# A change to a kernel

A Trainium2 kernel in raw Bass. Each change is traced through the code before it is run; then its result is given, and at the end why.

## The inputs

The reference program's inputs, by name, type and shape:

~~~text
L0_attn_hidden_states: float32 [2, 1024, 128]
L0_attn_in_proj_w: float32 [512, 128]
L0_attn_conv_w: float32 [256, 4]
L0_attn_conv_b: float32 [256]
L0_attn_out_proj_w: float32 [128, 256]
L0_attn_log_dt: float32 [256]
L0_attn_A_re: float32 [256, 16]
L0_attn_A_im: float32 [256, 16]
L0_attn_C_re: float32 [256, 16]
L0_attn_C_im: float32 [256, 16]
L0_attn_D_skip: float32 [256]
L0_ffn_wqkv: float32 [2, 128, 1536]
L0_ffn_q_scale: float32 [2, 64]
L0_ffn_k_scale: float32 [2, 64]
L0_ffn_wo: float32 [2, 512, 128]
L0_ffn_ln_g: float32 [2, 128]
L0_ffn_ln_b: float32 [2, 128]
L0_ffn_w1: float32 [2, 128, 682]
L0_ffn_b1: float32 [2, 682]
L0_ffn_w2: float32 [2, 341, 128]
L0_ffn_b2: float32 [2, 128]
~~~

## The kernel

This version passes the check below. Parts that the changes do not touch are left out, as marked.

~~~python
from contextlib import ExitStack
import numpy as np
import concourse.bass as bass
from concourse import mybir
F32 = mybir.dt.float32
BF16 = mybir.dt.bfloat16
ALU = mybir.AluOpType
ACT = mybir.ActivationFunctionType
AX = mybir.AxisListType
P = 128
B, N = 2, 1024
T = B * N
TILES = T // P
SEQ_TILES = N // P
CHUNK = 512
CHUNKS = T // CHUNK
D = 128
H, DH = 8, 64
INNER = H * DH
WIN = 64
DEPTH = 2
HID = D * 4 * 2 // 3
HB = [(f, min(P, HID - f)) for f in range(0, HID, P)]
FB = len(HB)
EPS = 1e-5
MASKED = -1e38
PAD = 3
ROW = PAD + N
RUN = DEPTH * TILES
LCHUNKS = DEPTH * CHUNKS
HB_ORDER = (0, 2, 1)
LAST_STEP = 4 * (LCHUNKS - 1) + 10
NORMS = CHUNKS + LCHUNKS + CHUNKS
C_ID, C_CEN, C_ONE, C_W = 0, P, 2 * P, 2 * P + 1
NPAR = 10
INITS = 11
DIN, NS = 2 * D, 16
GC = P // NS
GR = DIN // GC
TV = list(range(16)) + [16 * a for a in range(8)] + [16 * a + 1 for a in range(8)] + [P]
NTV = len(TV)
SEL = 2 * P - GC
POWER_STEPS = 20
AHEAD = 3
TRING = 8
ARENA = 37920
MIX_LOADS = 8
PI_A = 6.28125
PI_B = float(np.float32(np.round((2 * np.pi - PI_A) * 2 ** 20) / 2 ** 20))
PI_C = float(np.float32(2 * np.pi - PI_A - PI_B))
PI_IN = 3.1415925
MAGIC = 1.5 * 2 ** 23
def bc(ap, shape):
    return ap.to_broadcast(list(shape))
def col(c):
    return c // 2 * ROW + PAD + c % 2 * CHUNK
def tok(t):
    return t // SEQ_TILES * ROW + PAD + t % SEQ_TILES * P
def build(nc, ins, kpad, rotd, out):
    with ExitStack() as ctx:
        def sb(name, shape, dt=F32):
            return ctx.enter_context(nc.sbuf_tensor(name, shape, dt))
        def sem(name):
            return ctx.enter_context(nc.semaphore(name))
# ... lines 65 to 74 left out
        xb = sb("xb", [P, B * ROW])
        wo = sb("wo", [P, DEPTH, INNER // P, D])
        w1 = sb("w1", [P, DEPTH, 2 * HID])
        w2 = sb("w2", [P, DEPTH, FB, D])
# ... lines 79 to 93 left out
            def take(*shape):
                nonlocal at
                n = int(np.prod(shape))
                ap = arena[:, at:at + n]
                at += n
                assert at <= end, (at, end)
                names = "abcde"[:len(shape)]
                if len(shape) > 1:
                    ap = ap.rearrange(f"p ({' '.join(names)}) -> p {' '.join(names)}",
                                      **{k: v_ for k, v_ in zip(names, shape)})
                return ap
            return take
        VT_AT = 2 * CHUNK
        GT_AT = VT_AT + 2 * GR * P
        XS_AT = GT_AT + 2 * GR * P
        XT_AT = XS_AT + 2 * T
        WT_AT = XT_AT + DIN * 2 * TILES
# ... lines 111 to 146 left out
        hs = take(T)
        sq = [take(2 * INNER) for _ in range(2)]
        t1 = [take(2 * INNER) for _ in range(2)]
        t2 = [take(2 * INNER) for _ in range(2)]
        qkn = [take(2 * INNER) for _ in range(2)]
        qT = take(4, P)
        prob = take(2, 4, P)
        pT = take(2, 4, P)
        take = carver(XS_AT, XT_AT)
        gel = take(FB, CHUNK)
        hid = take(FB, CHUNK)
        hsh = take(CHUNK)
        y = take(CHUNK)
        raw_c = gel.rearrange("p a b -> p (a b)")[:, 0:SEQ_TILES * 2 * DH].rearrange(
            "p (t a d) -> p t a d", t=SEQ_TILES, a=2)
        raw_s = hid.rearrange("p a b -> p (a b)")[:, 0:SEQ_TILES * 2 * DH].rearrange(
            "p (t a d) -> p t a d", t=SEQ_TILES, a=2)
        raw_m = gel[:, 2, :].rearrange("p (a b) -> p a b", a=4)
        qks = y[:, 0:DEPTH * 2 * DH].rearrange("p (l a d) -> p l a d", l=DEPTH, a=2)
        take = carver(XT_AT, WT_AT)
        rot = take(2, DEPTH, SEQ_TILES, 2, DH)
        rot_a, rot_b = rot[:, 0], rot[:, 1]
        wqkv = take(DEPTH, 3 * INNER)
        oT = take(4, P)
        bank = [ctx.enter_context(nc.psum_tensor(f"bank{i}", [P, CHUNK], F32)) for i in range(8)]
        QB, KB = bank[0], bank[1]
        SC = [bank[2], bank[3]]
        TQ, TK = bank[4], bank[5]
        OB = bank[6]
        OT = bank[7]
        WO = bank[7][:, 0:P]
        UP = [(bank[0], bank[1]), (bank[7], bank[6]), (bank[2], bank[3])]
        s_const = sem("s_const")
        s_rawm = sem("s_rawm")
        s_mask = sem("s_mask")
        s_raw = sem("s_raw")
        s_x = [sem(f"s_x{c}") for c in range(CHUNKS)]
        s_wa = [sem(f"s_wa{l}") for l in range(DEPTH)]
        s_wo_in = [sem(f"s_wo_in{l}") for l in range(DEPTH)]
        s_w1 = sem("s_w1")
        s_w2 = sem("s_w2")
        s_rotl = [sem(f"s_rotl{l}") for l in range(DEPTH)]
        s_rotd = sem("s_rotd")
        s_init = sem("s_init")
        s_b1 = sem("s_b1")
        s_bc = sem("s_bc")
        s_hs = [sem(f"s_hs{c}") for c in range(CHUNKS)]
        s_q = sem("s_q")
        s_k = sem("s_k")
        s_rq = sem("s_rq")
        s_rk = sem("s_rk")
        s_sqq = sem("s_sqq")
        s_sqk = sem("s_sqk")
        s_ss = sem("s_ss")
        s_cl = sem("s_cl")
        s_rn = sem("s_rn")
        s_add = sem("s_add")
        s_qkn = sem("s_qkn")
        s_tq = sem("s_tq")
        s_tk = sem("s_tk")
        s_eq = sem("s_eq")
        s_ek = sem("s_ek")
        s_sc = sem("s_sc")
        s_mx = sem("s_mx")
        s_exp = sem("s_exp")
        s_p0 = sem("s_p0")
        s_p1 = sem("s_p1")
        s_ep0 = sem("s_ep0")
        s_ep1 = sem("s_ep1")
        s_v = sem("s_v")
        s_ev = sem("s_ev")
        s_vm = [sem(f"s_vm{i}") for i in range(3)]
        s_pv = sem("s_pv")
        s_rs = sem("s_rs")
        s_pn = sem("s_pn")
        s_eo = sem("s_eo")
        s_wo = sem("s_wo")
        s_res = sem("s_res")
        s_hsh = sem("s_hsh")
        s_cen = sem("s_cen")
        s_csb = sem("s_csb")
        s_var = sem("s_var")
        s_vare = sem("s_vare")
        s_rstd = sem("s_rstd")
        s_rb = sem("s_rb")
        s_yn = sem("s_yn")
        s_ag = sem("s_ag")
        s_gel = sem("s_gel")
        s_hid = sem("s_hid")
        s_down = sem("s_down")
        s_fin = sem("s_fin")
        s_mac = sem("s_mac")
        s_mc = sem("s_mc")
        s_dt = sem("s_dt")
        s_pw = sem("s_pw")
        s_mag = sem("s_mag")
        s_trig = sem("s_trig")
        s_link = sem("s_link")
        s_g = sem("s_g")
        s_g1 = sem("s_g1")
        s_row = sem("s_row")
        s_rowp = sem("s_rowp")
        s_w = sem("s_w")
        s_nca = sem("s_nca")
        s_plink = sem("s_plink")
        s_vt = sem("s_vt")
        s_ve = sem("s_ve")
        s_kk = sem("s_kk")
        s_kp = sem("s_kp")
        s_kd = sem("s_kd")
        s_toep = [sem(f"s_toep{i}") for i in range(TRING)]
        s_ipk = sem("s_ipk")
        s_in = sem("s_in")
        s_silu = sem("s_silu")
        s_xt = sem("s_xt")
        s_xe = sem("s_xe")
        s_u = sem("s_u")
        s_um = sem("s_um")
        s_ur = sem("s_ur")
        s_r = sem("s_r")
        s_tg = sem("s_tg")
        s_yg = sem("s_yg")
        s_ye = sem("s_ye")
        s_yk = sem("s_yk")
        s_yl = sem("s_yl")
        s_xz = sem("s_xz")
        s_yt = sem("s_yt")
        s_yz = sem("s_yz")
        s_op = sem("s_op")
        s_mix = sem("s_mix")
        s_out = sem("s_out")
        K_SLOT = {(0, 0): 0, (1, 0): 1, (1, 1): 2, (0, 1): 3}
        NMIX = CHUNKS + LCHUNKS
        def xcols(x, c):
            return x[:, col(c):col(c) + CHUNK]
        def main(c):
            return x_main[:, c * CHUNK:(c + 1) * CHUNK]
        def flat(ap):
            return ap.rearrange("p a b -> p (a b)")
        def live(i):
            return 0 <= i < RUN
        def done(i):
            return min(max(i + 1, 0), RUN)
        def norm_center(pe, n, bk, rhs):
            pe.matmul(bk[:, :], center, rhs, start=True, stop=True).then_inc(s_cen, 1)
        def norm_square(act, n, bk, dst):
            act.wait_ge(s_cen, n + 1)
            if n > 1:
                act.wait_ge(s_var, n - 1)
            act.activation(sqf[:, n % 2, :], bk[:, :], ACT.Square)
            act.activation(dst, bk[:, :], ACT.Copy).then_inc(s_csb, 1)
        def norm_var(pe, n, bk):
            pe.wait_ge(s_csb, n + 1)
            for j in range(4):
                last = pe.matmul(bk[:, j:j + 1], sqf[:, n % 2, j * P:(j + 1) * P], ones,
                                 start=True, stop=True, skip_group_check=True)
            last.then_inc(s_var, 1)
        def norm_vare(dve, n, bk):
            dve.wait_ge(s_var, n + 1)
            if n > 3:
                dve.wait_ge(s_rstd, n - 3)
            dve.tensor_scalar(vare[:, n % 4, :], bk[:, 0:4], 1.0 / D, EPS, ALU.mult, ALU.add).then_inc(s_vare, 1)
        def norm_pow(pool, n):
            pool.wait_ge(s_vare, n + 1)
            if n > 3:
                pool.wait_ge(s_rb, n - 3)
            pool.tensor_tensor(rstd[:, n % 4, :], vare[:, n % 4, :], exp_half[:, 0:4], ALU.pow).then_inc(s_rstd, 1)
        def norm_spread(pe, n, bk):
            pe.wait_ge(s_rstd, n + 1)
            for j in range(4):
                last = pe.transpose(bk[:, j * P:(j + 1) * P], bc(rstd[:, n % 4, j:j + 1], (P, P)), ident)
            last.then_inc(s_rb, 1)
        def norm_scale(dve, n, bk, dst):
            dve.wait_ge(s_rb, n + 1)
            dve.wait_ge(s_csb, n + 1)
            dve.tensor_tensor(dst, dst, bk[:, :], ALU.mult).then_inc(s_yn, 1)
        def norm_at(m, k):
            if k in (0, 2, 4):
                c = k // 2 + 1
                return NORMS * m + c, c, None
            if k % 4 == 0 and 8 <= k <= 4 * (LCHUNKS + 1):
                c = k // 4 - 2
                return NORMS * m + CHUNKS + c, None, c
            return None
        def ups_at(k):
            c = (k - 9) // 4
            return c if k % 4 == 1 and 0 <= c < LCHUNKS else None
        def downs_at(k):
            c = (k - 10) // 4
            return c if k % 4 == 2 and 0 <= c < LCHUNKS else None
        def norm_dst(c):
            return y if c is None else xcols(xa, c)
        def macaron_pe(pe, m):
            t0, n0, c0 = RUN * m, NORMS * m, LCHUNKS * m
            def ready(c):
                if m == 0:
                    pe.wait_ge(s_x[c], 16)
                else:
                    pe.wait_ge(s_mix, c + 1)
            def queries_keys(i):
                t, s, l = t0 + i, i % TILES, i // TILES
                if s == 0:
                    pe.wait_ge(s_wa[l], 16 * (m + 1))
                if s % 4 == 0:
                    pe.wait_ge(s_hs[s // 4], 32 * (DEPTH * m + l + 1))
                if m == 1 and i == 0:
                    pe.wait_ge(s_yz, 2 * CHUNKS)
                if t:
                    pe.wait_ge(s_sqq, t)
                c = downs_at(i)
                if c is not None:
                    pe.wait_ge(s_hid, FB * (c0 + c) + 1)
                x = hs[:, s * P:(s + 1) * P]
                pe.matmul(QB[:, :], x, wqkv[:, l, 0:INNER], start=True, stop=True).then_inc(s_q, 1)
                if t:
                    pe.wait_ge(s_sqk, t)
                pe.matmul(KB[:, :], x, wqkv[:, l, INNER:2 * INNER], start=True, stop=True).then_inc(s_k, 1)
            def values(i):
                t, s, l = t0 + i, i % TILES, i // TILES
                if live(i - 1):
                    pe.wait_ge(s_eq, t)
                elif m == 1:
                    pe.wait_ge(s_mix, CHUNKS)
                pe.matmul(TQ[:, :], hs[:, s * P:(s + 1) * P], wqkv[:, l, 2 * INNER:3 * INNER],
                          start=True, stop=True).then_inc(s_v, 1)
            def transposes(i):
                t = t0 + i
                pe.wait_ge(s_qkn, t + 1)
                if live(i - 2):
                    pe.wait_ge(s_ep1, t - 1)
                else:
                    pe.wait_ge(s_ev, t + 1)
                x = qkn[t % 2]
                for j in range(4):
                    last = pe.transpose(TQ[:, j * P:(j + 1) * P], x[:, j * P:(j + 1) * P], ident)
                last.then_inc(s_tq, 1)
                if live(i - 2):
                    pe.wait_ge(s_ep0, t - 1)
                elif live(i - 1):
                    pe.wait_ge(s_ek, t)
                for j in range(4):
                    last = pe.transpose(TK[:, j * P:(j + 1) * P], x[:, INNER + j * P:INNER + (j + 1) * P], ident)
                last.then_inc(s_tk, 1)
            def scores(i, k):
                t, s = t0 + i, i % TILES
                if t:
                    pe.wait_ge(s_exp, t)
                c = downs_at(k)
                if c is not None:
                    pe.wait_ge(s_hid, FB * (c0 + c) + 2)
                first = int(s % SEQ_TILES != 0)
                for w in range(2):
                    for r in range(2):
                        h = slice(DH * r, DH * (r + 1))
                        other = int(w != r)
                        pe.matmul(SC[r][WIN * w:WIN * (w + 1), :], ident_bf[h, h],
                                  bc(masks[h, first, other:other + 1, :], (WIN, 4, P)),
                                  start=True, stop=False, skip_group_check=True)
                pe.wait_ge(s_eq, t + 1)
                pe.wait_ge(s_ek, t + 1)
                p = t % 2
                for hb in range(4):
                    for w in range(2):
                        ka = K_SLOT[(p, 0)]
                        kb = K_SLOT[(p, 1)] if w else K_SLOT[(1 - p, 1)]
                        for r in range(2):
                            last = pe.matmul(
                                SC[r][WIN * w:WIN * (w + 1), hb * P:(hb + 1) * P],
                                qT[DH * r:DH * (r + 1), hb, WIN * w:WIN * (w + 1)],
                                kT[DH * r:DH * (r + 1), hb, ka:kb + 1:kb - ka, :],
                                start=False, stop=True, skip_group_check=True)
                last.then_inc(s_sc, 1)
            def prob_transposes(i):
                t = t0 + i
                pe.wait_ge(s_pn, t + 1)
                if live(i + 1):
                    pe.wait_ge(s_ek, t + 2)
                else:
                    pe.wait_ge(s_ep0, t)
                for j in range(4):
                    last = pe.transpose(TK[:, j * P:(j + 1) * P], prob[:, 0, j, :], ident)
                last.then_inc(s_p0, 1)
                if live(i + 2):
                    pe.wait_ge(s_ev, t + 3)
                elif live(i + 1):
                    pe.wait_ge(s_eq, t + 2)
                else:
                    pe.wait_ge(s_ep1, t)
                for j in range(4):
                    last = pe.transpose(TQ[:, j * P:(j + 1) * P], prob[:, 1, j, :], ident)
                last.then_inc(s_p1, 1)
            def context(i, k):
                t = t0 + i
                pe.wait_ge(s_ep0, t + 1)
                pe.wait_ge(s_ep1, t + 1)
                pe.wait_ge(s_vm[t % 3], 32 * (t // 3 + 1))
                if t:
                    pe.wait_ge(s_eo, t)
                if norm_at(m, k) is not None:
                    pe.wait_ge(s_vare, norm_at(m, k)[0] + 1)
                if norm_at(m, k - 1) is not None:
                    pe.wait_ge(s_yn, norm_at(m, k - 1)[0] + 1)
                if downs_at(k) is not None:
                    pe.wait_ge(s_fin, c0 + downs_at(k) + 1)
                for j in range(4):
                    for r in range(2):
                        h = 2 * j + r
                        for w, vv in ((0, vmix[t % 3]), (1, v[t % 3])):
                            last = pe.matmul(OB[DH * r:DH * (r + 1), j * P + WIN * w:j * P + WIN * (w + 1)],
                                             vv[:, h, :], pT[:, r, j, WIN * w:WIN * (w + 1)],
                                             start=True, stop=True, skip_group_check=True)
                last.then_inc(s_pv, 1)
            def out_project(i, k):
                t, l = t0 + i, i // TILES
                if m == 0 and i % TILES == 0:
                    pe.wait_ge(s_wo_in[l], 16)
                pe.wait_ge(s_eo, t + 1)
                if t:
                    pe.wait_ge(s_res, t)
                if downs_at(k) is not None:
                    pe.wait_ge(s_hid, FB * (c0 + downs_at(k)) + FB)
                if m == 0 and i == 0:
                    pe.wait_ge(s_bc, 1)
                for j in range(4):
                    last = pe.matmul(WO, wo[:, l, j, :], oT[:, j, :], start=(j == 0), stop=(j == 3),
                                     skip_group_check=True)
                last.then_inc(s_wo, 1)
            def center_chunk(k):
                n, outer, c = norm_at(m, k)
                if done(k - 4):
                    pe.wait_ge(s_eo, t0 + done(k - 4))
                if n:
                    pe.wait_ge(s_yn, n)
                if c:
                    pe.wait_ge(s_fin, c0 + c)
                if outer is not None:
                    ready(outer)
                    norm_center(pe, n, OB, main(outer))
                else:
                    pe.wait_ge(s_hsh, 32 * (c0 + c + 1))
                    norm_center(pe, n, OB, hsh)
            def spread_chunk(k):
                n = norm_at(m, k)[0]
                if done(k - 3):
                    pe.wait_ge(s_eo, t0 + done(k - 3))
                pe.wait_ge(s_vare, n + 1)
                norm_spread(pe, n, OB)
            def ups(c, k):
                l = c // CHUNKS
                if c == 0 and m == 0:
                    pe.wait_ge(s_bc, 2)
                    pe.wait_ge(s_w2, 32 * DEPTH)
                pe.wait_ge(s_yn, n0 + CHUNKS + c + 1)
                for f in HB_ORDER:
                    at, w = HB[f]
                    if f == 0:
                        pe.wait_ge(s_sqq, t0 + done(k))
                        pe.wait_ge(s_sqk, t0 + done(k))
                    elif f == 1:
                        pe.wait_ge(s_res, t0 + done(k - 4))
                        pe.wait_ge(s_eo, t0 + done(k - 3))
                    else:
                        pe.wait_ge(s_exp, t0 + done(k - 2))
                    for g in range(2):
                        last = pe.matmul(UP[f][g][0:w, :], w1[:, l, g * HID + at:g * HID + at + w], y,
                                         start=True, stop=True)
                    last.then_inc(s_ag, 1)
            def downs(c):
                l = c // CHUNKS
                pe.wait_ge(s_hid, FB * (c0 + c) + FB)
                for u, f in enumerate(HB_ORDER):
                    w = HB[f][1]
                    last = pe.matmul(OB[:, :], w2[0:w, l, f, :], hid[0:w, f, :], start=(u == 0), stop=(u == FB - 1))
                last.then_inc(s_down, 1)
            def bias_up():
                pe.wait_ge(s_w1, 16 * (DEPTH + 1))
                for l in range(DEPTH):
                    for f, (at, w) in enumerate(HB):
                        for g in range(2):
                            e = (l * 2 + g) * FB + f
                            last = pe.matmul(OT[0:w, e:e + 1], w1[:, l, g * HID + at:g * HID + at + w],
                                             par[:, l, 1:2], start=True, stop=True, skip_group_check=True)
                last.then_inc(s_b1, 1)
            ready(0)
            norm_center(pe, n0, OB, main(0))
            norm_var(pe, n0, OB)
            pe.wait_ge(s_vare, n0 + 1)
            norm_spread(pe, n0, OB)
            for k in range(LAST_STEP + 1):
                if m == 0 and k == 2:
                    pe.wait_ge(s_mask, 1)
                if live(k - 2):
                    transposes(k - 2)
                if live(k):
                    queries_keys(k)
                if norm_at(m, k) is not None:
                    center_chunk(k)
                if norm_at(m, k - 1) is not None:
                    spread_chunk(k - 1)
                if live(k - 1):
                    values(k - 1)
                if live(k - 2):
                    scores(k - 2, k)
                if live(k - 3):
                    prob_transposes(k - 3)
                if downs_at(k) is not None:
                    downs(downs_at(k))
                if norm_at(m, k) is not None:
                    norm_var(pe, norm_at(m, k)[0], OB)
                if m == 0 and k == 3:
                    bias_up()
                if live(k - 4):
                    out_project(k - 4, k)
                if live(k - 3):
                    context(k - 3, k)
                if ups_at(k) is not None:
                    ups(ups_at(k), k)
        def macaron_act(act, m):
            t0, n0, c0 = RUN * m, NORMS * m, LCHUNKS * m
            def query_copy(i):
                t = t0 + i
                act.wait_ge(s_tq, t + 1)
                if t:
                    act.wait_ge(s_sc, t)
                act.activation(qT, TQ[:, :].rearrange("p (j c) -> p j c", j=4), ACT.Copy).then_inc(s_eq, 1)
            def key_copy(i):
                t = t0 + i
                act.wait_ge(s_tk, t + 1)
                a, c = K_SLOT[(t % 2, 0)], K_SLOT[(t % 2, 1)]
                act.activation(kT[:, :, a:c + 1:c - a, :], TK[:, :].rearrange("p (j h c) -> p j h c", j=4, h=2),
                               ACT.Copy).then_inc(s_ek, 1)
            def square(i, bk, at, s_from, s_to):
                t = t0 + i
                act.wait_ge(s_from, t + 1)
                if t > 1:
                    act.wait_ge(s_ss, t - 1)
                act.activation(sq[t % 2][:, at:at + INNER], bk[:, :], ACT.Square).then_inc(s_to, 1)
            def prob_copy(i, r, bk, s_from, s_to):
                t = t0 + i
                act.wait_ge(s_from, t + 1)
                if t and r == 0:
                    act.wait_ge(s_pv, t)
                act.activation(pT[:, r, :, :], bk[:, :].rearrange("p (j c) -> p j c", j=4), ACT.Copy).then_inc(s_to, 1)
            def value_copy(i):
                t = t0 + i
                act.wait_ge(s_v, t + 1)
                if t > 2:
                    act.wait_ge(s_pv, t - 2)
                if t > 1:
                    act.wait_ge(s_vm[(t - 2) % 3], 32 * ((t - 2) // 3 + 1))
                act.activation(v[t % 3][:, :, :], TQ[:, :].rearrange("p (h c) -> p h c", h=H),
                               ACT.Copy).then_inc(s_ev, 1)
            def context_copy(i):
                t = t0 + i
                act.wait_ge(s_pv, t + 1)
                if t:
                    act.wait_ge(s_wo, t)
                act.activation(oT, OB[:, :].rearrange("p (j c) -> p j c", j=4), ACT.Copy).then_inc(s_eo, 1)
            def exponent(i):
                t = t0 + i
                act.wait_ge(s_mx, t + 1)
                if t:
                    act.wait_ge(s_p1, t)
                if t > 1:
                    act.wait_ge(s_rs, t - 1)
                for r in range(2):
                    for j in range(4):
                        last = act.activation(prob[:, r, j, :], SC[r][:, j * P:(j + 1) * P], ACT.Exp,
                                              bias=mx[:, 4 * r + j:4 * r + j + 1],
                                              accum_out=esum[:, t % 2, 4 * r + j:4 * r + j + 1])
                last.then_inc(s_exp, 1)
            def gelus(c):
                l = c // CHUNKS
                if m == 0 and c == 0:
                    act.wait_ge(s_bc, 1)
                for u, f in enumerate(HB_ORDER):
                    w = HB[f][1]
                    act.wait_ge(s_ag, FB * (c0 + c) + u + 1)
                    act.activation(gel[0:w, f, :], UP[f][1][0:w, :], ACT.Gelu,
                                   bias=b1c[0:w, l, 1, f:f + 1]).then_inc(s_gel, 1)
                act.activation(spare[:, 1:2], spare[:, 0:1], ACT.Exp)
            norm_square(act, n0, OB, norm_dst(0))
            for k in range(LAST_STEP + 1):
                if m == 0 and k == 8:
                    act.wait_ge(s_mc, 16 * MIX_LOADS)
                    act.activation(sm[:, 0, :], prm[:, 0, :], ACT.Exp).then_inc(s_dt, 1)
                if live(k - 2):
                    query_copy(k - 2)
                    key_copy(k - 2)
                if live(k):
                    square(k, QB, 0, s_rq, s_sqq)
                if norm_at(m, k) is not None:
                    n, outer, c = norm_at(m, k)
                    norm_square(act, n, OB, norm_dst(outer))
                if live(k - 1):
                    value_copy(k - 1)
                if live(k):
                    square(k, KB, INNER, s_rk, s_sqk)
                if live(k - 3):
                    prob_copy(k - 3, 0, TK, s_p0, s_ep0)
                    prob_copy(k - 3, 1, TQ, s_p1, s_ep1)
                if live(k - 2):
                    exponent(k - 2)
                if live(k - 3):
                    context_copy(k - 3)
                if ups_at(k) is not None:
                    gelus(ups_at(k))
        def macaron_dve(dve, m):
            t0, n0, c0 = RUN * m, NORMS * m, LCHUNKS * m
            def rotate(i, bk, j, s_from, s_to):
                t, s, l = t0 + i, i % TILES, i // TILES
                if m == 0 and j == 0 and s == 0:
                    dve.wait_ge(s_rotl[l], 1)
                if j == 0 and t > 1:
                    dve.wait_ge(s_qkn, t - 1)
                dve.wait_ge(s_from, t + 1)
                ta, tbb = rot_a[:, l, s % SEQ_TILES, j, :], rot_b[:, l, s % SEQ_TILES, j, :]
                src = bk[:, :].rearrange("p (h d) -> p h d", h=H)
                o1 = t1[t % 2][:, j * INNER:(j + 1) * INNER].rearrange("p (h d) -> p h d", h=H)
                o2 = t2[t % 2][:, j * INNER:(j + 1) * INNER].rearrange("p (h d) -> p h d", h=H)
                dve.tensor_tensor(o1, src, bc(ta.unsqueeze(1), (P, H, DH)), ALU.mult)
                dve.tensor_tensor(o2[:, :, 0:32], src[:, :, 32:64], bc(tbb[:, 0:32].unsqueeze(1), (P, H, 32)), ALU.mult)
                dve.tensor_tensor(o2[:, :, 32:64], src[:, :, 0:32], bc(tbb[:, 32:64].unsqueeze(1), (P, H, 32)),
                                  ALU.mult).then_inc(s_to, 1)
            def row_max(i):
                t = t0 + i
                dve.wait_ge(s_sc, t + 1)
                if t:
                    dve.wait_ge(s_exp, t)
                for r in range(2):
                    last = dve.tensor_reduce(mx[:, 4 * r:4 * r + 4], SC[r][:, :].rearrange("p (h d) -> p h d", d=P),
                                             AX.X, ALU.max, negate=True)
                last.then_inc(s_mx, 1)
            def recip(i):
                t = t0 + i
                dve.wait_ge(s_exp, t + 1)
                if t:
                    dve.wait_ge(s_pn, t)
                dve.reciprocal(rsum[:, :], esum[:, t % 2, :]).then_inc(s_rs, 1)
                dve.wait_ge(s_rs, t + 1)
                for r in range(2):
                    last = dve.tensor_tensor(prob[:, r, :, :], prob[:, r, :, :],
                                             bc(rsum[:, 4 * r:4 * r + 4].unsqueeze(2), (P, 4, P)), ALU.mult)
                last.then_inc(s_pn, 1)
            def squares_sum(i):
                t = t0 + i
                dve.wait_ge(s_sqq, t + 1)
                dve.wait_ge(s_sqk, t + 1)
                if t:
                    dve.wait_ge(s_cl, t)
                dve.tensor_reduce(ssum[:, :], sq[t % 2].rearrange("p (h d) -> p h d", d=DH), AX.X,
                                  ALU.add).then_inc(s_ss, 1)
            def clip(i):
                t = t0 + i
                dve.wait_ge(s_ss, t + 1)
                if t > 1:
                    dve.wait_ge(s_rn, t - 1)
                dve.tensor_scalar(smax[:, t % 2, :], ssum[:, :], 1e-24, None, ALU.max).then_inc(s_cl, 1)
            def residual(i):
                t, s = t0 + i, i % TILES
                dve.wait_ge(s_wo, t + 1)
                dve.tensor_tensor(xb[:, tok(s):tok(s) + P], xa[:, tok(s):tok(s) + P], WO, ALU.add).then_inc(s_res, 1)
            def gates(c):
                l = c // CHUNKS
                for u, f in enumerate(HB_ORDER):
                    w = HB[f][1]
                    dve.wait_ge(s_gel, FB * (c0 + c) + u + 1)
                    dve.scalar_tensor_tensor(out=hid[0:w, f, :], in0=UP[f][0][0:w, :], scalar=b1c[0:w, l, 0, f:f + 1],
                                             in1=gel[0:w, f, :], op0=ALU.add, op1=ALU.mult).then_inc(s_hid, 1)
            def finish(c):
                l, q = c // CHUNKS, c % CHUNKS
                dve.wait_ge(s_down, c0 + c + 1)
                dve.scalar_tensor_tensor(out=xcols(xa, q), in0=OB[:, :], scalar=par[:, l, 2:3], in1=xcols(xb, q),
                                         op0=ALU.add, op1=ALU.add).then_inc(s_fin, 1)
                if l == DEPTH - 1:
                    dve.wait_ge(s_fin, c0 + c + 1)
                    dve.scalar_tensor_tensor(out=main(q), in0=xcols(xa, q), scalar=0.5, in1=main(q),
                                             op0=ALU.mult, op1=ALU.add).then_inc(s_mac, 1)
            def fold_norm():
                dve.wait_ge(s_b1, 1)
                for l in range(DEPTH):
                    for w, f in ((HB[0][1], slice(0, FB - 1)), (HB[-1][1], slice(FB - 1, FB))):
                        b = OT[0:w, l * 2 * FB:(l + 1) * 2 * FB].rearrange("p (g f) -> p g f", g=2)
                        last = dve.tensor_tensor(b1c[0:w, l, :, f], b[:, :, f],
                                                 par[0:w, l, 4:4 + 2 * FB].rearrange("p (g f) -> p g f", g=2)[:, :, f],
                                                 ALU.add)
                last.then_inc(s_bc, 1)
                for l in range(DEPTH):
                    last = dve.tensor_scalar(w1[:, l, :], w1[:, l, :], par[:, l, 0:1], None, ALU.mult)
                last.then_inc(s_bc, 1)
            norm_vare(dve, n0, OB)
            norm_scale(dve, n0, OB, norm_dst(0))
            if m == 0:
                rotary(dve, 0)
                dve.wait_ge(s_rawm, 16)
                dve.tensor_copy(ident_bf[:, :], ident)
                dve.tensor_copy(masks.rearrange("p a b c -> p (a b) c"), raw_m).then_inc(s_mask, 1)
            else:
                dve.wait_ge(s_rotd, 32)
            power = 0
            for k in range(LAST_STEP + 1):
                if live(k - 3):
                    recip(k - 3)
                if live(k):
                    rotate(k, QB, 0, s_q, s_rq)
                    rotate(k, KB, 1, s_k, s_rk)
                if norm_at(m, k - 1) is not None:
                    n, outer, c = norm_at(m, k - 1)
                    norm_scale(dve, n, OB, norm_dst(outer))
                if live(k - 2):
                    row_max(k - 2)
                if live(k):
                    squares_sum(k)
                    clip(k)
                if norm_at(m, k) is not None:
                    norm_vare(dve, norm_at(m, k)[0], OB)
                if downs_at(k) is not None:
                    finish(downs_at(k))
                if m == 0 and k == 3:
                    fold_norm()
                if live(k - 4):
                    residual(k - 4)
                if ups_at(k) is not None:
                    gates(ups_at(k))
                elif m == 0 and k >= 8 and power < POWER_STEPS:
                    if power == 0:
                        dve.wait_ge(s_mc, 16 * MIX_LOADS)
                        dve.wait_ge(s_dt, 1)
                    power_step(dve, power)
                    power += 1
        def macaron_pool(pool, m):
            t0, n0 = RUN * m, NORMS * m
            def add_halves(i):
                t = t0 + i
                pool.wait_ge(s_rq, t + 1)
                pool.wait_ge(s_rk, t + 1)
                pool.tensor_tensor(t1[t % 2], t1[t % 2], t2[t % 2], ALU.add).then_inc(s_add, 1)
            def inverse_norm(i):
                t = t0 + i
                pool.wait_ge(s_cl, t + 1)
                if t:
                    pool.wait_ge(s_qkn, t)
                pool.tensor_tensor(rn[:, :], smax[:, t % 2, :], exp_half[:, :], ALU.pow).then_inc(s_rn, 1)
            def scale(i):
                t = t0 + i
                pool.wait_ge(s_rn, t + 1)
                pool.wait_ge(s_add, t + 1)
                if t > 1:
                    pool.wait_ge(s_tk, t - 1)
                pool.tensor_tensor(qkn[t % 2].rearrange("p (h d) -> p h d", d=DH),
                                   t1[t % 2].rearrange("p (h d) -> p h d", d=DH),
                                   bc(rn[:, :].unsqueeze(2), (P, 2 * H, DH)), ALU.mult).then_inc(s_qkn, 1)
            norm_pow(pool, n0)
            if m == 0:
                rotary(pool, 1)
            for k in range(LAST_STEP + 1):
                if live(k):
                    add_halves(k)
                if norm_at(m, k) is not None:
                    norm_pow(pool, norm_at(m, k)[0])
                if live(k):
                    inverse_norm(k)
                    scale(k)
        def macaron_sync(sp, m):
            t0, n0, c0 = RUN * m, NORMS * m, LCHUNKS * m
            def shifted(c):
                at = col(c)
                for half in range(2):
                    rows = slice(half * 64, half * 64 + 64)
                    sp.dma_start(hs[rows, c * CHUNK:(c + 1) * CHUNK],
                                 xa[rows, at - half:at - half + CHUNK]).then_inc(s_hs[c], 16)
            def shifted_norm(c):
                sp.wait_ge(s_res, t0 + 4 * c + 4)
                if c0 + c:
                    sp.wait_ge(s_cen, n0 + CHUNKS + c)
                at = col(c % CHUNKS)
                for half in range(2):
                    rows = slice(half * 64, half * 64 + 64)
                    sp.dma_start(hsh[rows, :], xb[rows, at - half:at - half + CHUNK]).then_inc(s_hsh, 16)
            def mix_values(i):
                t = t0 + i
                sp.wait_ge(s_ev, t + 1)
                if t > 2:
                    sp.wait_ge(s_pv, t - 2)
                sp.dma_start(vmix[t % 3][0:64, :, :], v[t % 3][0:64, :, :]).then_inc(s_vm[t % 3], 16)
                sp.dma_start(vmix[t % 3][64:128, :, :], v[(t + 2) % 3][64:128, :, :]).then_inc(s_vm[t % 3], 16)
            sp.wait_ge(s_yn, n0 + 1)
            shifted(0)
            for k in range(LAST_STEP + 1):
                if m == 0:
                    later_loads(sp, k)
                if live(k - 1):
                    mix_values(k - 1)
                if norm_at(m, k - 1) is not None and norm_at(m, k - 1)[1] is not None:
                    n, c, _ = norm_at(m, k - 1)
                    sp.wait_ge(s_yn, n + 1)
                    shifted(c)
                c = downs_at(k)
# ... lines 845 to 902 left out
        def rotary(eng, l):
            eng.wait_ge(s_raw, 48)
            for tab, raw, to, fro in ((rot_a, raw_c, slice(0, DH), slice(0, DH)),
                                      (rot_b, raw_s, slice(0, 32), slice(32, 64)),
                                      (rot_b, raw_s, slice(32, 64), slice(0, 32))):
                last = eng.tensor_tensor(tab[:, l, :, :, to], raw[:, :, :, to],
                                         bc(qks[:, l, :, fro].unsqueeze(1), (P, SEQ_TILES, 2, to.stop - to.start)),
                                         ALU.mult)
            last.then_inc(s_rotl[l], 1)
        def mix_banks(c):
            return bank[c % 2], bank[2 + c % 2], bank[4 + c % 2]
# ... lines 914 to 928 left out
        def mix_norm_act(act):
            for c in range(CHUNKS):
                norm_square(act, NMIX + c, mix_banks(c)[0], xcols(xa, c))
        def mix_norm_dve(dve, beside):
            for k in range(CHUNKS + 1):
                if k < CHUNKS:
                    norm_vare(dve, NMIX + k, mix_banks(k)[2])
                    beside(k)
                if k:
                    norm_scale(dve, NMIX + k - 1, mix_banks(k - 1)[1], xcols(xa, k - 1))
        def outer_product(eng, link, out, scratch, a_, g0, groups, imag):
            shape = (P, groups, 8, 16)
            o4 = out.rearrange("p g (a b) -> p g a b", b=16)
            t4 = scratch[:, 0:groups * P].rearrange("p (g a b) -> p g a b", g=groups, b=16)
            left = lambda c: bc(a_[:, c, g0:g0 + groups, :].unsqueeze(3), shape)
            right = lambda c: bc(w_t[:, c, g0:g0 + groups, 0:16].unsqueeze(2), shape)
            eng.tensor_tensor(o4, left(0), right(1 if imag else 0), ALU.mult)
            link(eng.tensor_tensor(t4, left(1), right(0 if imag else 1), ALU.mult))
            return eng.tensor_tensor(o4, o4, t4, ALU.add if imag else ALU.subtract)
# ... lines 948 to 952 left out
            def x_to_tokens(n):
                blk, c = divmod(n, CHUNKS)
                pe.wait_ge(s_silu, n + 1)
                if n > 1:
                    pe.wait_ge(s_xe, n - 1)
                for j in range(4):
                    last = pe.transpose(bank[2 + n % 2][:, j * P:(j + 1) * P], xs[:, blk, 4 * c + j, :], ident)
                last.then_inc(s_xt, 1)
# ... lines 961 to 1017 left out
            def to_tokens(q):
                pe.wait_ge(s_ye, q + 1)
                if q > 1:
                    pe.wait_ge(s_yl, q - 1)
                for j in range(4):
                    last = pe.transpose(bank[2 + q % 2][:, j * P:(j + 1) * P], tmp[:, q % 2, j * P:(j + 1) * P], ident)
                last.then_inc(s_yk, 1)
# ... lines 1025 to 1056 left out
            def project(c):
                pe.wait_ge(s_yz, 2 * c + 2)
                if c > 1:
                    pe.wait_ge(s_mix, c - 1)
                for blk in range(2):
                    last = pe.matmul(bank[4 + c % 2][:, :], opw[:, blk, :], yz[:, 2 * (c % 2) + blk, :],
                                     start=(blk == 0), stop=(blk == 1))
                last.then_inc(s_op, 1)
# ... lines 1065 to 1083 left out
            def silu(u):
                e, c = divmod(u, CHUNKS)
                act.wait_ge(s_in, u + 1)
                if e < 2:
                    act.activation(xs[:, e, 4 * c:4 * c + 4, ::-1], bank[u % 2][:, :].rearrange("p (t i) -> p t i", i=P),
                                   ACT.Silu, bias=chp[:, e:e + 1]).then_inc(s_silu, 1)
                else:
                    act.activation(xcols(zs[e - 2], c), bank[u % 2][:, :],
                                   ACT.Silu).then_inc(s_silu, 1)
            def x_to_tokens(n):
                blk, c = divmod(n, CHUNKS)
                act.wait_ge(s_xt, n + 1)
                for a in range(2):
                    last = act.activation(
                        x_tok[:, blk * P // 2:(blk + 1) * P // 2, 3 * a, 4 * c:4 * c + 4].rearrange("p u t -> p t u"),
                        bank[2 + n % 2][:, :].rearrange("p (t u a) -> p t u a", t=4, a=2)[:, :, :, a], ACT.Copy)
                last.then_inc(s_xe, 1)
# ... lines 1101 to 1112 left out
            def to_tokens(q):
                act.wait_ge(s_yk, q + 1)
                act.activation(ysb[:, 4 * q * GC:4 * (q + 1) * GC, :].rearrange("p h t -> p (h t)"),
                               bank[2 + q % 2][:, :], ACT.Copy).then_inc(s_yl, 1)
# ... lines 1117 to 1124 left out
            def link(ins):
                linked[0] += 1
                ins.then_inc(s_link, 1)
                dve.wait_ge(s_link, linked[0])
# ... lines 1129 to 1221 left out
            def residual(c):
                dve.wait_ge(s_op, c + 1)
                xm = x_main[:, c * CHUNK:(c + 1) * CHUNK]
                tt(xm, xm, bank[4 + c % 2][:, :], ALU.add).then_inc(s_mix, 1)
# ... lines 1226 to 1237 left out
            def link(ins):
                linked[0] += 1
                ins.then_inc(s_plink, 1)
                pool.wait_ge(s_plink, linked[0])
# ... lines 1242 to 1254 left out
        def mixer_sync(sp):
            sp.wait_ge(s_kp, 1)
            sp.dma_start(kpad.rearrange("(a p) t -> p a t", p=P), kp).then_inc(s_kd, 16)
            sp.wait_ge(s_kd, 16)
            for g in range(GR):
                if g >= TRING:
                    sp.wait_ge(s_tg, g - TRING + 1)
                elif g % 2 == 0:
                    sp.wait_ge(s_u, 2 * g + 4)
                src = bass.AP(tensor=kpad.tensor, offset=kpad.offset + g * GC * 2 * P, ap=[[1, P], [2 * P, GC], [1, P]])
                sp.dma_start(toep[g % TRING], src).then_inc(s_toep[g % TRING], 16)
# ... lines 1266 to 1305 left out
        def _(act):
            act.wait_ge(s_init, INITS)
            macaron_act(act, 0)
            mixer_act(act)
            macaron_act(act, 1)
        @block.vector
        def _(dve):
            dve.wait_ge(s_const, 16)
            dve.wait_ge(s_init, INITS)
            macaron_dve(dve, 0)
            mixer_dve(dve)
            macaron_dve(dve, 1)
        @block.tensor
        def _(pe):
            pe.wait_ge(s_const, 16)
            pe.wait_ge(s_init, INITS)
            macaron_pe(pe, 0)
            mixer_pe(pe)
            macaron_pe(pe, 1)
def shape_constants():
# ... lines 1326 to 1346 left out
    c = np.stack([np.tile(cos * sc, 2) * qk_scale, np.tile(cos / sc, 2)], 1)
# ... lines 1348 to 1355 left out
def kernel(**inputs):
# ... lines 1357 to 1384 left out
    for name, arr in arrays.items():
        arr = np.ascontiguousarray(arr)
        feeds["in_" + name] = arr
        aps[name] = nc.dram_tensor("in_" + name, arr.shape, mybir.dt.from_np(arr.dtype), kind="ExternalInput").ap()
    out = nc.dram_tensor("out_x", (P, T), F32, kind="ExternalOutput").ap()
    kpad = nc.dram_tensor("kpad", (DIN, 2 * P), F32, kind="Internal").ap()
    rotd = nc.dram_tensor("rotd", (P, 2 * DEPTH * SEQ_TILES * 2 * DH), F32, kind="Internal").ap()
# ... lines 1392 to 1395 left out
~~~

## The check

Each version is built for the chip and then run in the instruction-level simulator with its race detector on. The run must end, and the outputs must be finite and agree with the reference within bounds. A version can fail by a data race, a semaphore race, a deadlock, NaN or inf, wrong values, a read of memory that it has not written, or a refusal by the build. The simulator fills memory that was never written with NaN and refuses most reads of bytes that still belong to an earlier tile.

## Change 1, to the kernel above

~~~diff
--- before.py
+++ after.py
@@ -633,14 +633,13 @@
                 if live(k - 2):
                     query_copy(k - 2)
                     key_copy(k - 2)
-                if live(k):
-                    square(k, QB, 0, s_rq, s_sqq)
                 if norm_at(m, k) is not None:
                     n, outer, c = norm_at(m, k)
                     norm_square(act, n, OB, norm_dst(outer))
                 if live(k - 1):
                     value_copy(k - 1)
                 if live(k):
+                    square(k, QB, 0, s_rq, s_sqq)
                     square(k, KB, INNER, s_rk, s_sqk)
                 if live(k - 3):
                     prob_copy(k - 3, 0, TK, s_p0, s_ep0)
~~~

### Trace

1. The single hunk is in `macaron_act`. It removes `square(k, QB, 0, s_rq, s_sqq)` from between `key_copy(k - 2)` and `norm_square`, and puts it after `value_copy(k - 1)`, directly before `square(k, KB, ...)`. Touched: bank 0 (QB), `sq[t % 2][:, 0:INNER]`, `s_rq`, `s_ss`, `s_sqq`. The same `live(k)` guard applies, so 32 executions remain per macaron.

2. New ACT order in step k, the one Exp ahead of it at m=0, k=8 apart: query_copy(k-2), key_copy(k-2), norm_square(k), value_copy(k-1), square Q(k), square K(k), prob copies(k-3), exponent(k-2), context_copy(k-3), and then the gelus where `ups_at(k)` gives a chunk. The questions: does norm_square or value_copy now wait on something that needs square Q of the same step, and did either lean on its waits?

3. Waiters of `s_sqq`: `queries_keys(i)` waits for t, meaning square Q(k-1) of the previous ACT step. `squares_sum(k)` waits for both `s_sqq` and `s_sqk` at t+1. `ups` waits for both at `t0 + done(k)`. The last two already needed square K(k), which stood after value_copy before the change. So neither gains a new dependency.

4. First trip, m=0, k=0. ACT goes to norm_square for n=1, waiting `s_cen` ≥ 2. PE: `queries_keys(0)` has t=0, so no `s_sqq` wait; it waits for `s_wa[0]` and `s_hs[0]` ≥ 32. SP gives the latter after `s_yn` ≥ 1 from the prologue. Then `center_chunk(0)` waits `s_yn` ≥ 1 and `s_x[1]`. None needs square Q(0). ACT proceeds, then square Q(0) waits `s_rq` ≥ 1 from the DVE's rotate, which needs only `s_q` and the tables. No cycle.

5. Middle trip, k=8, chunk c=0. PE's route to the center matmul: transposes(6) needs `s_qkn` ≥ 7 and prob copies up to tile 4, ACT step 7. queries_keys(8) needs `s_sqq` ≥ 8, `s_sqk` ≥ 8, ACT step 7. `center_chunk(8)` needs `s_eo` ≥ done(4)=5, context_copy(4) in ACT step 7, and `s_hsh` ≥ 32, which rests on `s_res` ≥ 4, residual(3) in DVE step 7. DVE step 7 needs squares of tile 7 at most. SP's exact place for `shifted_norm` is in left-out lines; its visible mix_values waits are on `s_ev`, which is not delayed by moving the square later, and on `s_pv`, which needs squares of earlier tiles only.

6. Value side at k=8: `value_copy(7)` waits `s_v` ≥ 8. `values(7)` needs `s_eq` ≥ 7, query_copy(6), already issued before it in ACT step 8. `s_pv` ≥ 5 is context(4) in PE step 7. No need of square Q(8). Last trips: k=31 has both squares, value_copy(30), and no norm; k=32 has value_copy(31) alone. At k=32, `center_chunk` needs only ACT and DVE step 31 and earlier, and SP's `s_hsh` copies. No cycle.

7. Lost ordering: square Q waited `s_rq` ≥ t+1 and `s_ss` ≥ t-1 ahead of norm_square. Norm_square writes `sqf`, guarded by `s_var` ≥ n-1, and `xa` or `y`. In macaron 0, `y` also holds `qks`, read by both rotary calls. Is the k=8 write safe against Pool's `rotary(pool, 1)`? PE's transposes(6) waited `s_qkn` ≥ 7 before the center matmul. Pool tile work follows rotary over the same partition shares, and the increment needs all cores complete. The DVE rotary precedes the fourth `s_yn` increment, which PE waits for in `center_chunk(8)`. Earlier `ups` reads of `y` precede `s_cen` in PE order; the Trainium skill's TensorE page states that matmuls complete in program order.

8. Macaron 1, k=0: norm_square writes xa chunk 1 before square Q. PE passed `pe.wait_ge(s_yz, 2 * CHUNKS)` in queries_keys(0) and `s_mix` ≥ 2 before this center matmul, so `s_cen` carries the ordering after mixer use. Left-out mixer lines hide the full aliases.

9. value_copy writes `v[t % 3]`: old context readers close with `s_pv` ≥ t-2, and the other DMA reader with `s_vm[(t - 2) % 3]`. For t=7 that is `s_vm[2]` ≥ 64, both DMAs of tile 5. Tile 4's DMAs were awaited by context(4). `s_rq` played no part.

10. Bank 0 stays occupied longer. The DVE read ends before `s_rq`; PE's next write waits `s_sqq`; `ups` f=0 waits `s_sqq` and `s_sqk`; queries_keys after gates waits `s_hid`. For `sq`, the overwrite at t waits `s_ss` ≥ t-1, which covers tile t-2 with the same parity. Both closed by unchanged waits. Each counter keeps one incrementing engine.

11. `later_loads`, parts of `macaron_sync` and the mixer are left out; no verdict is drawn from them. The riskiest changed access is the early `y`/`xa` write at norm_square; `act.wait_ge(s_cen, n + 1)`, behind PE's waits, closes it. The move should cost some time on Q and leave results unchanged. The forecast is a pass.

Verdict before the run: it passes the check (chance of passing: 94 in 100).

### Result

The version passed the check. It also gave the right result on a Trainium2 chip.

## Why change 1 passed

A near version failed with a data race:

~~~text
PsumBankConflict: PSUM bank conflict (core 0): Activation READ(bank0) and the earlier DVE READ(bank0) both use PSUM bank 0, partitions 0-31, and nothing orders them: the earlier instruction is DVE instruction #10 and engine Activation is only synchronized with DVE instructions through #2.
Prior Instruction I-3840 : DVE TensorTensor out=[dt.float32@arena_set+10368:[[37920, 128], [64, 8], [1, 32]]] in=[dt.float32@bank0_set:[[512, 128], [64, 8], [1, 32]], dt.float32@arena_set+23584:[[37920, 128], [0, 8], [1, 32]]] op=AluOpType.mult  update:S[s_rq]++1
[cut]
~~~

From that version to this one:

~~~diff
--- before.py
+++ after.py
@@ -354,5 +354,4 @@
                 if t:
                     pe.wait_ge(s_sqq, t)
-                    pe.wait_ge(s_rq, t)
                 c = downs_at(i)
                 if c is not None:
@@ -362,5 +361,4 @@
                 if t:
                     pe.wait_ge(s_sqk, t)
-                    pe.wait_ge(s_rk, t)
                 pe.matmul(KB[:, :], x, wqkv[:, l, INNER:2 * INNER], start=True, stop=True).then_inc(s_k, 1)
             def values(i):
@@ -505,5 +503,4 @@
                         pe.wait_ge(s_sqq, t0 + done(k))
                         pe.wait_ge(s_sqk, t0 + done(k))
-                        pe.wait_ge(s_rk, t0 + done(k))
                     elif f == 1:
                         pe.wait_ge(s_res, t0 + done(k - 4))
@@ -637,6 +634,4 @@
                     query_copy(k - 2)
                     key_copy(k - 2)
-                if live(k):
-                    square(k, QB, 0, s_q, s_sqq)
                 if norm_at(m, k) is not None:
                     n, outer, c = norm_at(m, k)
@@ -645,5 +640,6 @@
                     value_copy(k - 1)
                 if live(k):
-                    square(k, KB, INNER, s_k, s_sqk)
+                    square(k, QB, 0, s_rq, s_sqq)
+                    square(k, KB, INNER, s_rk, s_sqk)
                 if live(k - 3):
                     prob_copy(k - 3, 0, TK, s_p0, s_ep0)
~~~

The easiest place to break is bank 0, which holds QB and is read by two engines. The DVE's `rotate(k, QB, 0, s_q, s_rq)` reads it, and ACT's square reads it again. The moved call is still `square(k, QB, 0, s_rq, s_sqq)`. Its `act.wait_ge(s_from, t + 1)` therefore waits for the increment on rotate's third, last QB read. PE refills QB only after `pe.wait_ge(s_sqq, t)`, so the next rotate cannot overlap this square either.

The near version called `square(k, QB, 0, s_q, s_sqq)`, and `s_q` says only that the matmul is done. Its message names a DVE TensorTensor that reads `bank0_set` and updates `s_rq`, which is that third rotate read. ACT was synchronized only through DVE instruction #2, while this read is #10. The ACT instruction is not printed; it is likely the QB square. KB had the same form with `s_k`, which the message does not show.

The rule comes from the message and from the Trainium skill's PSUM page: two engines may not access one bank and 32-partition quadrant at once, reads against reads included. Moving the call behind `norm_square` and `value_copy` closes no cycle, because the work feeding those two needs squares of earlier tiles only.

The trace in hindsight. The forecast was right. Steps 3 to 6 decide that no cycle forms. Step 10 comes nearest to the real risk with "The DVE read ends before `s_rq`", but it never sets the ACT read against the DVE read of bank 0. Step 11 ranks the `y`/`xa` write as riskiest instead.

Step 6 is false in "k=32 has value_copy(31) alone": 32 % 4 is 0 and 32 lies within 8 to 36, so `norm_at` gives c = 6 and `norm_square` runs there too. Its conclusion stands, since no square runs at k=32.

Steps 5, 8 and 11 touch left-out lines of `macaron_sync`, the mixer and `later_loads`. The pass settles those doubts for the simulated run, and the chip's right result is separate evidence.

To carry over. When an ACT read of a PSUM bank and quadrant that the DVE also reads is moved, check that a wait still orders the two reads, as the one on `s_rq` does here and one on the matmul's `s_q` alone does not, and that no work ahead of it in the new order needs its result.
